# Expert SwiGLU: earlier reading of each tile's destination rows through a staging buffer, and a reordered x1 load in the combine stage

A Trainium2 kernel in raw Bass, reviewed for correctness before it was run.

## The reference

~~~python
import numpy as np
import jax
import jax.numpy as jnp
def _softmax(x, axis=-1):
    return jax.nn.softmax(x, axis=axis)
def _gelu(x):
    return jax.nn.gelu(x, approximate=True)
def _silu(x):
    return jax.nn.silu(x)
def _sigmoid(x):
    return jax.nn.sigmoid(x)
def _layernorm(x, axis=-1, eps=1e-05):
    m = jnp.mean(x, axis=axis, keepdims=True)
    v = jnp.var(x, axis=axis, keepdims=True)
    return (x - m) / jnp.sqrt(v + eps)
def _scatter_add(tgt, idx, src, axis=0):
    return tgt.at[idx].add(src)
def _segment_sum(src, seg, n):
    return jax.ops.segment_sum(src, seg, n)
kernel_name = 'mk_sandwich_d1_jaxref_r4_2f2326'
def setup_inputs(seed: int=0):
    np.random.seed(seed)
    _w = jnp.asarray
    def _L0_attn_setup():
        import jax, jax.numpy as jnp
        import numpy as np
        from jax import lax
        SHIFT = 1
        GAMMA = 0.25
        def q_shift_1d(x, shift=SHIFT, gamma=GAMMA):
            B, T, C = x.shape
            c1 = int(C * gamma)
            c2 = int(C * gamma * 2)
            fwd = jnp.pad(x[:, :T - shift, :c1], ((0, 0), (shift, 0), (0, 0)))
            bwd = jnp.pad(x[:, shift:, c1:c2], ((0, 0), (0, shift), (0, 0)))
            return jnp.concatenate([fwd, bwd, x[:, :, c2:]], axis=-1)
        def wkv_scan(w, u, k, v):
            B, T, C = k.shape
            ew = jnp.exp(w)
            def step(carry, kv):
                a, b = carry
                kt, vt = kv
                eku = jnp.exp(u + kt)
                out = (a + eku * vt) / (b + eku)
                ek = jnp.exp(kt)
                return ((a * ew + ek * vt, b * ew + ek), out)
            k_t = jnp.moveaxis(k, 1, 0)
            v_t = jnp.moveaxis(v, 1, 0)
            init = (jnp.zeros((B, C), k.dtype), jnp.zeros((B, C), k.dtype))
            _, ys = lax.scan(step, init, (k_t, v_t))
            return jnp.moveaxis(ys, 0, 1)
        key = jax.random.key(seed)
        ks = jax.random.split(key, 10)
        B, T, C = (8, 1024, 256)
        s = 1.0 / np.sqrt(C)
        return {'x': jax.random.normal(ks[0], (B, T, C), jnp.float32), 'Wk': jax.random.normal(ks[1], (C, C), jnp.float32) * s, 'Wv': jax.random.normal(ks[2], (C, C), jnp.float32) * s, 'Wr': jax.random.normal(ks[3], (C, C), jnp.float32) * s, 'Wo': jax.random.normal(ks[4], (C, C), jnp.float32) * s, 'spatial_decay': jax.random.normal(ks[5], (C,), jnp.float32), 'spatial_first': jax.random.normal(ks[6], (C,), jnp.float32), 'mix_k': jax.random.uniform(ks[7], (C,), jnp.float32), 'mix_v': jax.random.uniform(ks[8], (C,), jnp.float32), 'mix_r': jax.random.uniform(ks[9], (C,), jnp.float32)}
    _L0_attn_in = _L0_attn_setup()
    def _L0_ffn_setup():
        import jax, jax.numpy as jnp
        import numpy as np
        DIM = 256
        INTER = 256
        E = 8
        TOPK = 2
        ROUTE_SCALE = 1.0
        SHARED_INTER = 512
        B, S = (4, 512)
        def _moe_forward(x, gate_w, gate_b, w1, b1, w3, b3, w2, b2, ws1, bs1, ws3, bs3, ws2, bs2):
            Bq, Sq, D = x.shape
            xt = x.reshape(-1, D)
            logits = (xt @ gate_w.T + gate_b).astype(jnp.float32)
            scores = jax.nn.softmax(logits, axis=-1)
            top_w, top_i = jax.lax.top_k(scores, TOPK)
            weights = (top_w * ROUTE_SCALE).astype(x.dtype)
            gate_dense = jnp.sum(jax.nn.one_hot(top_i, E, dtype=x.dtype) * weights[..., None], axis=1)
            def expert(w1e, b1e, w3e, b3e, w2e, b2e):
                h = jax.nn.silu(xt @ w1e.T + b1e) * (xt @ w3e.T + b3e)
                return h @ w2e.T + b2e
            outs = jax.vmap(expert)(w1, b1, w3, b3, w2, b2)
            y = jnp.einsum('etd,te->td', outs, gate_dense)
            z = jax.nn.silu(xt @ ws1.T + bs1) * (xt @ ws3.T + bs3) @ ws2.T + bs2
            return (y + z).reshape(Bq, Sq, D)
        key = jax.random.key(seed)
        ks = jax.random.split(key, 10)
        def w(k, shape, scale=0.02):
            return jax.random.normal(k, shape, jnp.float32) * scale
        return {'x': jax.random.normal(ks[0], (B, S, DIM), jnp.float32), 'gate_w': w(ks[1], (E, DIM)), 'gate_b': jnp.zeros((E,), jnp.float32), 'w1': w(ks[2], (E, INTER, DIM)), 'b1': jnp.zeros((E, INTER), jnp.float32), 'w3': w(ks[3], (E, INTER, DIM)), 'b3': jnp.zeros((E, INTER), jnp.float32), 'w2': w(ks[4], (E, DIM, INTER)), 'b2': jnp.zeros((E, DIM), jnp.float32), 'ws1': w(ks[5], (SHARED_INTER, DIM)), 'bs1': jnp.zeros((SHARED_INTER,), jnp.float32), 'ws3': w(ks[6], (SHARED_INTER, DIM)), 'bs3': jnp.zeros((SHARED_INTER,), jnp.float32), 'ws2': w(ks[7], (DIM, SHARED_INTER)), 'bs2': jnp.zeros((DIM,), jnp.float32)}
    _L0_ffn_in = _L0_ffn_setup()
    _d = {'L0_attn_x': _L0_attn_in['x'], 'L0_attn_Wk': _L0_attn_in['Wk'], 'L0_attn_Wv': _L0_attn_in['Wv'], 'L0_attn_Wr': _L0_attn_in['Wr'], 'L0_attn_Wo': _L0_attn_in['Wo'], 'L0_attn_spatial_decay': _L0_attn_in['spatial_decay'], 'L0_attn_spatial_first': _L0_attn_in['spatial_first'], 'L0_attn_mix_k': _L0_attn_in['mix_k'], 'L0_attn_mix_v': _L0_attn_in['mix_v'], 'L0_attn_mix_r': _L0_attn_in['mix_r'], 'L0_ffn_gate_w': _L0_ffn_in['gate_w'], 'L0_ffn_gate_b': _L0_ffn_in['gate_b'], 'L0_ffn_w1': _L0_ffn_in['w1'], 'L0_ffn_b1': _L0_ffn_in['b1'], 'L0_ffn_w3': _L0_ffn_in['w3'], 'L0_ffn_b3': _L0_ffn_in['b3'], 'L0_ffn_w2': _L0_ffn_in['w2'], 'L0_ffn_b2': _L0_ffn_in['b2'], 'L0_ffn_ws1': _L0_ffn_in['ws1'], 'L0_ffn_bs1': _L0_ffn_in['bs1'], 'L0_ffn_ws3': _L0_ffn_in['ws3'], 'L0_ffn_bs3': _L0_ffn_in['bs3'], 'L0_ffn_ws2': _L0_ffn_in['ws2'], 'L0_ffn_bs2': _L0_ffn_in['bs2']}
    _x0 = _d['L0_attn_x']
    _d['L0_attn_x'] = jax.random.normal(jax.random.fold_in(jax.random.key(seed), 1), (16, 512, 256), dtype=_x0.dtype)
    del _x0
    return _d
def reference(L0_attn_x, L0_attn_Wk, L0_attn_Wv, L0_attn_Wr, L0_attn_Wo, L0_attn_spatial_decay, L0_attn_spatial_first, L0_attn_mix_k, L0_attn_mix_v, L0_attn_mix_r, L0_ffn_gate_w, L0_ffn_gate_b, L0_ffn_w1, L0_ffn_b1, L0_ffn_w3, L0_ffn_b3, L0_ffn_w2, L0_ffn_b2, L0_ffn_ws1, L0_ffn_bs1, L0_ffn_ws3, L0_ffn_bs3, L0_ffn_ws2, L0_ffn_bs2):
    def _L0_attn_ref(x, Wk, Wv, Wr, Wo, spatial_decay, spatial_first, mix_k, mix_v, mix_r):
        import jax, jax.numpy as jnp
        import numpy as np
        from jax import lax
        SHIFT = 1
        GAMMA = 0.25
        def q_shift_1d(x, shift=SHIFT, gamma=GAMMA):
            B, T, C = x.shape
            c1 = int(C * gamma)
            c2 = int(C * gamma * 2)
            fwd = jnp.pad(x[:, :T - shift, :c1], ((0, 0), (shift, 0), (0, 0)))
            bwd = jnp.pad(x[:, shift:, c1:c2], ((0, 0), (0, shift), (0, 0)))
            return jnp.concatenate([fwd, bwd, x[:, :, c2:]], axis=-1)
        def wkv_scan(w, u, k, v):
            B, T, C = k.shape
            ew = jnp.exp(w)
            def step(carry, kv):
                a, b = carry
                kt, vt = kv
                eku = jnp.exp(u + kt)
                out = (a + eku * vt) / (b + eku)
                ek = jnp.exp(kt)
                return ((a * ew + ek * vt, b * ew + ek), out)
            k_t = jnp.moveaxis(k, 1, 0)
            v_t = jnp.moveaxis(v, 1, 0)
            init = (jnp.zeros((B, C), k.dtype), jnp.zeros((B, C), k.dtype))
            _, ys = lax.scan(step, init, (k_t, v_t))
            return jnp.moveaxis(ys, 0, 1)
        B, T, C = x.shape
        xx = q_shift_1d(x)
        xk = x * mix_k + xx * (1.0 - mix_k)
        xv = x * mix_v + xx * (1.0 - mix_v)
        xr = x * mix_r + xx * (1.0 - mix_r)
        k = jnp.einsum('btc,oc->bto', xk, Wk)
        v = jnp.einsum('btc,oc->bto', xv, Wv)
        r = jnp.einsum('btc,oc->bto', xr, Wr)
        sr = jax.nn.sigmoid(r)
        wkv_out = wkv_scan(spatial_decay / T, spatial_first / T, k, v)
        return jnp.einsum('btc,oc->bto', sr * wkv_out, Wo)
    def _L0_ffn_ref(x, gate_w, gate_b, w1, b1, w3, b3, w2, b2, ws1, bs1, ws3, bs3, ws2, bs2):
        import jax, jax.numpy as jnp
        import numpy as np
        DIM = 256
        INTER = 256
        E = 8
        TOPK = 2
        ROUTE_SCALE = 1.0
        SHARED_INTER = 512
        B, S = (4, 512)
        def _moe_forward(x, gate_w, gate_b, w1, b1, w3, b3, w2, b2, ws1, bs1, ws3, bs3, ws2, bs2):
            Bq, Sq, D = x.shape
            xt = x.reshape(-1, D)
            logits = (xt @ gate_w.T + gate_b).astype(jnp.float32)
            scores = jax.nn.softmax(logits, axis=-1)
            top_w, top_i = jax.lax.top_k(scores, TOPK)
            weights = (top_w * ROUTE_SCALE).astype(x.dtype)
            gate_dense = jnp.sum(jax.nn.one_hot(top_i, E, dtype=x.dtype) * weights[..., None], axis=1)
            def expert(w1e, b1e, w3e, b3e, w2e, b2e):
                h = jax.nn.silu(xt @ w1e.T + b1e) * (xt @ w3e.T + b3e)
                return h @ w2e.T + b2e
            outs = jax.vmap(expert)(w1, b1, w3, b3, w2, b2)
            y = jnp.einsum('etd,te->td', outs, gate_dense)
            z = jax.nn.silu(xt @ ws1.T + bs1) * (xt @ ws3.T + bs3) @ ws2.T + bs2
            return (y + z).reshape(Bq, Sq, D)
        return _moe_forward(x, gate_w, gate_b, w1, b1, w3, b3, w2, b2, ws1, bs1, ws3, bs3, ws2, bs2)
    x = L0_attn_x
    x = x + _layernorm(_L0_attn_ref(_layernorm(x, axis=-1), L0_attn_Wk, L0_attn_Wv, L0_attn_Wr, L0_attn_Wo, L0_attn_spatial_decay, L0_attn_spatial_first, L0_attn_mix_k, L0_attn_mix_v, L0_attn_mix_r), axis=-1)
    x = x + _layernorm(_L0_ffn_ref(_layernorm(x, axis=-1), L0_ffn_gate_w, L0_ffn_gate_b, L0_ffn_w1, L0_ffn_b1, L0_ffn_w3, L0_ffn_b3, L0_ffn_w2, L0_ffn_b2, L0_ffn_ws1, L0_ffn_bs1, L0_ffn_ws3, L0_ffn_bs3, L0_ffn_ws2, L0_ffn_bs2), axis=-1)
    return x
_drawn_inputs = setup_inputs
def setup_inputs(seed=0):
    import zlib
    import numpy as np
    out = dict(_drawn_inputs(seed))
    spreads = {'L0_ffn_gate_b': (0.0, 0.1),
     'L0_ffn_b1': (0.0, 0.8),
     'L0_ffn_b3': (0.0, 0.8),
     'L0_ffn_b2': (0.0, 0.1),
     'L0_ffn_bs1': (0.0, 0.1),
     'L0_ffn_bs3': (0.0, 0.1),
     'L0_ffn_bs2': (0.0, 0.1)}
    factors = {'L0_attn_spatial_first': 200.0}
    for name, (base, spread) in spreads.items():
        noise = np.random.default_rng([zlib.crc32(name.encode()), seed]).standard_normal(out[name].shape)
        drawn = base * np.exp(spread * noise) if base else spread * noise
        out[name] = jnp.asarray(drawn.astype(out[name].dtype))
    for name, factor in factors.items():
        out[name] = (out[name] * factor).astype(out[name].dtype)
    return out
~~~

## The kernel before

This version passed the check below.

Parts that the change does not touch are left out, as marked.

~~~python
from contextlib import ExitStack
import concourse.bass as bass
from concourse import mybir
F32 = mybir.dt.float32
F32R = mybir.dt.float32r
ALU = mybir.AluOpType
ACT = mybir.ActivationFunctionType
P = 128
EPS = 1e-5
NOBODY = 1e9
def inside(s, n):
    return not isinstance(s, int) or 0 <= s < n
def wait(eng, sem, count):
    if not isinstance(count, int) or count > 0:
        eng.wait_ge(sem, count)
def hold(pool, scratch, held, step, *waits):
    for sem, count in waits:
        wait(pool, sem, count)
    wait(pool, held, step)
    pool.tensor_tensor(scratch[:, 0:1], scratch[:, 1:2], scratch[:, 1:2], ALU.add).then_inc(held, 1)
SCALES = 4
HALF, PER_ROW, EPSILON, MINUS_HALF = range(4)
# ... lines 23 to 50 left out
def time_mix(nc, x, attn_w, mix, decay, first, ident, x1_dram, xf_dram, slots_x):
    SEQS, T, C = x.shape
    SUBS = T // P
    ROW = slots_x.shape[1]
    CC = C // P
    SHIFTED = C // 4
    assert CC == 2 and SUBS == 4 and 2 * SHIFTED == P and T == 512 and SEQS % 2 == 0
    K, V, R = range(3)
    HERE, SHIFT, REST = range(3)
    with ExitStack() as ctx:
        def sb(name, shape, dt=F32):
            return ctx.enter_context(nc.sbuf_tensor(name, shape, dt))
        def psum(name, shape):
            return ctx.enter_context(nc.psum_tensor(name, shape, F32))
        def sem(name):
            return ctx.enter_context(nc.semaphore(name))
# ... lines 67 to 156 left out
        LOOP = (4, SEQS - 2)
# ... lines 158 to 256 left out
        def _(act):
# ... lines 258 to 260 left out
            def exps(s, c):
# ... lines 262 to 265 left out
                act.activation(ek[c][:, :], k_ps[c][:, :], ACT.Exp).then_inc(exps_ready, 1)
                act.activation(eku[c][:, :], k_ps[c][:, :], ACT.Exp, bias=u[:, c:c + 1]).then_inc(exps_ready, 1)
                act.activation(er[c][:, :], r_ps[c][:, :], ACT.Exp, scale=-1.0).then_inc(exps_ready, 1)
            def high(s, p):
# ... lines 270 to 288 left out
        def _(dve):
# ... lines 290 to 298 left out
            dve.wait_ge(consts_in, 64)
            dve.tensor_scalar(u[:, :], first_c[:, :], 1.0 / T, None, ALU.mult).then_inc(u_ready, 1)
            dve.tensor_scalar(unmix[:, :, :], mix_c[:, :, :], -1.0, 1.0, ALU.mult, ALU.add).then_inc(mixes_ready, 1)
            dve.wait_ge(mixes_ready, 1)
            dve.tensor_tensor(both[:, :, :], mix_c[:, :, :], unmix[:, :, :], ALU.add).then_inc(mixes_ready, 1)
            dve.wait_ge(mixes_ready, 2)
            dve.wait_ge(w_in, 16)
# ... lines 306 to 311 left out
            dve.tensor_copy(w_hi[:, :, :, :], w_mixed[:, :, :, :])
            dve.tensor_copy(wo_hi[:, :, :], w_raw[:, 3, :, :]).then_inc(mixed_ready, 1)
            dve.wait_ge(mixed_ready, 2)
            dve.tensor_tensor(w_lo[:, :, :, :], w_mixed[:, :, :, :], w_hi[:, :, :, :].bitcast(F32), ALU.subtract)
# ... lines 316 to 328 left out
            def moments_x(s, p):
                if inside(s, SEQS):
                    dve.wait_ge(x_loaded[p], landed(s, p))
                    moments(LN_X, s, p, x_in[p])
            def normalise_x(s, p):
                if inside(s, SEQS):
                    wait(dve, turned, s)
                    normalise(LN_X, s, p, xn, x_in[p]).then_inc(xn_ready, 1)
            def low(s, p):
                if inside(s, SEQS):
                    dve.wait_ge(zhi_ready, s + 1)
                    dve.tensor_tensor(z_lo[p][:, :, :], turn_ps[:, :, :], z_hi[p][:, :, :].bitcast(F32),
                                      ALU.subtract).then_inc(zlo_ready, 1)
            def scans(s, c):
                if not inside(s, SEQS):
                    return
                dve.wait_ge(exps_ready, 6 * s + 3 * c + 2)
                dve.tensor_tensor(ekv[c][:, :], ek[c][:, :], v_ps[c][:, :], ALU.mult).then_inc(ekv_ready, 1)
                dve.tensor_tensor(num[c][:, :], eku[c][:, :], v_ps[c][:, :], ALU.mult).then_inc(v_used, 1)
                wait(dve, bd_ready, 2 * s + c - 1)
                dve.tensor_tensor_scan(b_sum[c][:, 1:T + 1], ew[:, c:c + 1].to_broadcast([P, T]), ek[c][:, :],
                                       0.0, ALU.mult, ALU.add)
                dve.wait_ge(ekv_ready, 2 * s + c + 1)
                dve.tensor_tensor_scan(a_sum[c][:, 1:T + 1], ew[:, c:c + 1].to_broadcast([P, T]), ekv[c][:, :],
                                       0.0, ALU.mult, ALU.add).then_inc(scans_ready, 1)
            def gate(s, c):
                if not inside(s, SEQS):
# ... lines 356 to 358 left out
                dve.scalar_tensor_tensor(out=den[c][:, :], in0=er[c][:, :], scalar=1.0, in1=den[c][:, :],
                                         op0=ALU.add, op1=ALU.mult).then_inc(den_ready, 1)
                dve.wait_ge(den_ready, 2 * s + c + 1)
                dve.reciprocal(den[c][:, :], den[c][:, :]).then_inc(rec_ready, 1)
                dve.wait_ge(rec_ready, 2 * s + c + 1)
                wait(dve, glo_ready, 2 * s + c - 1)
                dve.tensor_tensor(g[c][:, :], num[c][:, :], den[c][:, :], ALU.mult).then_inc(g_ready, 1)
            def moments_o(s, p):
                if inside(s, SEQS):
# ... lines 368 to 377 left out
            def normalise_x1(s, p):
                if inside(s, SEQS):
                    wait(dve, xf_stored[p], landed(s - 2, p))
                    normalise(LN_X1, s, p, xf[p], x1[p]).then_inc(xf_ready, 1)
            def body(i, par):
                moments_x(i + 1, 1 - par)
# ... lines 384 to 395 left out
        def _(pool):
# ... lines 397 to 406 left out
            def running_sums(s, c):
# ... lines 408 to 411 left out
                wait(pool, g_ready, 2 * s + c - 1)
                pool.tensor_tensor(den[c][:, :], b_sum[c][:, 0:T], eku[c][:, :], ALU.add).then_inc(bd_ready, 1)
            def g_low(s, p, c):
                if not inside(s, SEQS):
# ... lines 416 to 419 left out
            def add_x(s, p):
                if not inside(s, SEQS):
                    return
                pool.wait_ge(on_ready, s + 1)
                pool.wait_ge(res_loaded[p], landed(s, p))
                wait(pool, x1_stored[p], landed(s - 2, p))
                wait(pool, xf_ready, s - 1)
                pool.tensor_tensor(x1[p][:, :, :], on[:, :, :], x_res[p][:, :, :], ALU.add).then_inc(x1_ready, 1)
            def body(i, par):
                inverse_std(LN_X, i + 1, 1 - par)
# ... lines 430 to 437 left out
def swiglu(nc, name, tiles, parts, src, dst, weights, biases, ident, route=None, expert_of=None):
    C = dst.shape[1]
    ROW = src.shape[1]
    CC, SUBS = C // P, 4
    T = SUBS * P
    INNER = parts * P
    W13, W2 = 2 * CC * INNER, parts * C
    WSETS = 2 if expert_of is not None else 1
    E = 8
    with ExitStack() as ctx:
        def sb(label, shape, dt=F32):
            return ctx.enter_context(nc.sbuf_tensor(f"{name}_{label}", shape, dt))
        def psum(label, shape):
            return ctx.enter_context(nc.psum_tensor(f"{name}_{label}", shape, F32))
        def sem(label):
            return ctx.enter_context(nc.semaphore(f"{name}_{label}"))
        eye = sb("eye", [P, P])
        w_raw = [sb(f"w_raw{p}", [P, W13 + W2]) for p in range(WSETS)]
        w13_hi = [sb(f"w13_hi{p}", [P, 2, CC, INNER], F32R) for p in range(WSETS)]
        w13_lo = [sb(f"w13_lo{p}", [P, 2, CC, INNER], F32R) for p in range(WSETS)]
        w2_hi = [sb(f"w2_hi{p}", [P, parts, C], F32R) for p in range(WSETS)]
        w2_lo = [sb(f"w2_lo{p}", [P, parts, C], F32R) for p in range(WSETS)]
        bias = [sb(f"bias{p}", [P, 2, parts]) for p in range(WSETS)]
        x_in = [sb(f"x_in{p}", [P, SUBS, ROW]) for p in range(2)]
        z_hi = [sb(f"z_hi{p}", [P, CC, T], F32R) for p in range(2)]
        z_lo = [sb(f"z_lo{p}", [P, CC, T], F32R) for p in range(2)]
        act_h = [sb(f"act_h{p}", [P, T]) for p in range(2)]
        h = [sb(f"h{p}", [P, T]) for p in range(2)]
        h_hi = [sb(f"h_hi{p}", [P, parts, T], F32R) for p in range(2)]
        h_lo = [sb(f"h_lo{p}", [P, parts, T], F32R) for p in range(2)]
        y = [sb(f"y{p}", [P, SUBS, C]) for p in range(2)]
        if expert_of is not None:
            row_at = [[sb(f"row_at{p}{j}", [P, 1], mybir.dt.uint32) for j in range(SUBS)] for p in range(2)]
            scratch = sb("scratch", [P, 2])
        turn_ps = psum("turn_ps", [P, CC, T])
        h1_ps = [psum(f"h1_ps{p}", [P, T]) for p in range(2)]
        h3_ps = [psum(f"h3_ps{p}", [P, T]) for p in range(2)]
        y_ps = psum("y_ps", [P, SUBS, C])
        if route:
            gw = sb("gw", [P, CC, E])
            gw_hi = sb("gw_hi", [P, CC, E], F32R)
            gw_lo = sb("gw_lo", [P, CC, E], F32R)
            gb = sb("gb", [P, E])
            logits_ps = turn_ps[:, 0, 0:SUBS * E].rearrange("p (j e) -> p j e", e=E)
        eye_in = sem("eye_in")
        w_loaded = [sem(f"w_loaded{p}") for p in range(WSETS)]
        bias_loaded = [sem(f"bias_loaded{p}") for p in range(WSETS)]
        w13_high = sem("w13_high")
        w13_split = sem("w13_split")
        w2_high = sem("w2_high")
        w2_split = sem("w2_split")
        x_loaded = [sem(f"x_loaded{p}") for p in range(2)]
        turned = sem("turned")
        zhi_ready = sem("zhi_ready")
        zlo_ready = sem("zlo_ready")
        h13_done = sem("h13_done")
        silu_ready = sem("silu_ready")
        h_ready = sem("h_ready")
        hhi_ready = sem("hhi_ready")
        hlo_ready = sem("hlo_ready")
        y_done = sem("y_done")
        y_read = sem("y_read")
        y_stored = [sem(f"y_stored{p}") for p in range(2)]
        Y_DMAS = 1 if expert_of is None else SUBS
        rows_read = sem("rows_read")
        scratch_ready = sem("scratch_ready")
        held = sem("held")
        if route:
            gw_in = sem("gw_in")
            gw_ready = sem("gw_ready")
            logits_done = sem("logits_done")
            logits_read = sem("logits_read")
        block = ctx.enter_context(nc.Block())
        LOOP = (4, tiles - 2)
        def words(ap):
            return ap.bitcast(F32)
        def rows(dram, i):
            return dram[bass.ds(i * T, T), :].rearrange("(j p) c -> p j c", p=P)
        @block.sync
        def _(sp):
            sp.dma_start(eye[:, :], ident).then_inc(eye_in, 16)
            if route:
                sp.dma_start(gw[:, :, :], route["w"]).then_inc(gw_in, 16)
                sp.dma_start(gb[:, :], route["b"].to_broadcast([P, E])).then_inc(gw_in, 16)
            if expert_of is None:
                sp.dma_start(w_raw[0][:, :], weights).then_inc(w_loaded[0], 16)
                sp.dma_start(bias[0][:, :, :], biases).then_inc(bias_loaded[0], 16)
            def expert(n):
                return sp.value_load(expert_of[0:1, bass.ds(n, 1)], min_val=0, max_val=E - 1)
            def body(i, par):
                n = i + 2
                if inside(n, tiles):
                    wait(sp, turned, n - 1)
                    if expert_of is not None:
                        wait(sp, rows_read, n - 1)
                    sp.dma_start(x_in[par][:, :, :], rows(src, n)).then_inc(x_loaded[par], 16)
                if expert_of is not None and inside(n, tiles):
                    e = expert(n)
                    wait(sp, w2_split, n - 1)
                    sp.dma_start(w_raw[par][:, :], weights[:, bass.ds(e * (W13 + W2), W13 + W2)])\
                        .then_inc(w_loaded[par], 16)
                n = i + 1
                if expert_of is not None and inside(n, tiles):
                    p = 1 - par
                    e = expert(n)
                    wait(sp, h_ready, (n - 1) * parts)
                    sp.dma_start(bias[p][:, :, :], biases[bass.ds(e, 1), :, :, :]
                                 .rearrange("a p b c -> p (a b) c")).then_inc(bias_loaded[p], 16)
                s = i - 1
                if expert_of is None and inside(s, tiles):
                    sp.wait_ge(y_read, s + 1)
                    sp.dma_start(rows(dst, s), y[1 - par][:, :, :]).then_inc(y_stored[1 - par], 16)
            steps(sp, body, -2, *LOOP, tiles + 1)
            for p in range(2):
                sp.wait_ge(y_stored[p], 16 * Y_DMAS * (tiles // 2))
        @block.tensor
        def _(pe):
            pe.wait_ge(eye_in, 16)
            def turn(s, p):
                if not inside(s, tiles):
                    return
                pe.wait_ge(x_loaded[p], landed(s, p))
                wait(pe, zlo_ready, s)
                if route:
                    wait(pe, logits_read, s)
                for c in range(CC):
                    for j in range(SUBS):
                        last = pe.transpose(turn_ps[:, c, j * P:(j + 1) * P],
                                            x_in[p][:, j, c * P:(c + 1) * P], eye[:, :])
                last.then_inc(turned, 1)
            def logits(s, p):
                if not inside(s, tiles):
                    return
# ... lines 571 to 573 left out
                for j in range(SUBS):
                    n = 0
                    for c in range(CC):
                        for a, w in ((z_hi, gw_hi), (z_lo, gw_hi), (z_hi, gw_lo)):
                            last = pe.matmul(logits_ps[:, j, :], a[p][:, c, j * P:(j + 1) * P], w[:, c, :],
                                             start=(n == 0), stop=(n == 5))
                            n += 1
                last.then_inc(logits_done, 1)
            def inner(s, p, q):
                if not inside(s, tiles):
                    return
                w = p % WSETS
                if q == 0:
                    pe.wait_ge(zlo_ready, s + 1)
                    if expert_of is not None:
                        pe.wait_ge(w13_split, s + 1)
                    elif isinstance(s, int) and s == 0:
                        pe.wait_ge(w13_split, 1)
                wait(pe, silu_ready, s * parts + q - 1)
                wait(pe, h_ready, s * parts + q - 1)
                for which, out in ((0, h1_ps[q % 2]), (1, h3_ps[q % 2])):
                    n = 0
# ... lines 596 to 601 left out
            def outer(s, p):
                if not inside(s, tiles):
                    return
                w = p % WSETS
                pe.wait_ge(hlo_ready, (s + 1) * parts)
                wait(pe, y_read, s)
                if expert_of is not None:
                    pe.wait_ge(w2_split, s + 1)
                elif isinstance(s, int) and s == 0:
                    pe.wait_ge(w2_split, 1)
                for j in range(SUBS):
                    n = 0
                    for q in range(parts):
                        for a, b in ((h_hi, w2_hi), (h_lo, w2_hi), (h_hi, w2_lo)):
                            last = pe.matmul(y_ps[:, j, :], a[p][:, q, j * P:(j + 1) * P], b[w][:, q, :],
                                             start=(n == 0), stop=(n == 3 * parts - 1))
                            n += 1
                last.then_inc(y_done, 1)
            def body(i, par):
                inner(i, par, 0)
# ... lines 622 to 627 left out
            steps(pe, body, -1, *LOOP, tiles + 1)
        def flat(w):
            return w.rearrange("p a b n -> p (a b n)") if len(w.shape) == 4 else w.rearrange("p a n -> p (a n)")
        @block.scalar
        def _(act):
            def high_w13(s, p):
                if not inside(s, tiles) or (expert_of is None and not (isinstance(s, int) and s == 0)):
                    return
                w = p % WSETS
                act.wait_ge(w_loaded[w], landed(s, p))
                wait(act, h13_done, (s - 1) * parts)
                act.activation(flat(w13_hi[w][:, :, :, :]), w_raw[w][:, 0:W13], ACT.Copy).then_inc(w13_high, 1)
            def high_w2(s, p):
                if not inside(s, tiles) or (expert_of is None and not (isinstance(s, int) and s == 0)):
                    return
                w = p % WSETS
                wait(act, y_done, s - 1)
                act.activation(flat(w2_hi[w][:, :, :]), w_raw[w][:, W13:W13 + W2], ACT.Copy).then_inc(w2_high, 1)
            def high(s, p):
                if not inside(s, tiles):
                    return
                act.wait_ge(turned, s + 1)
                wait(act, h13_done, (s - 1) * parts)
                if route:
                    wait(act, logits_done, s - 1)
                act.activation(z_hi[p][:, :, :], turn_ps[:, :, :], ACT.Copy).then_inc(zhi_ready, 1)
            def silu(s, p, q):
                if not inside(s, tiles):
                    return
                w = p % WSETS
                act.wait_ge(h13_done, s * parts + q + 1)
                if expert_of is not None:
                    act.wait_ge(bias_loaded[w], landed(s, p))
                elif isinstance(s, int) and s == 0:
                    act.wait_ge(bias_loaded[w], 16)
                wait(act, h_ready, s * parts + q - 1)
                act.activation(act_h[q % 2][:, :], h1_ps[q % 2][:, :], ACT.Silu, bias=bias[w][:, 0, q:q + 1])\
                    .then_inc(silu_ready, 1)
            def h_high(s, p, q):
                if not inside(s, tiles):
                    return
                act.wait_ge(h_ready, s * parts + q + 1)
                wait(act, y_done, s - 1)
                act.activation(h_hi[p][:, q, :], h[q % 2][:, :], ACT.Copy).then_inc(hhi_ready, 1)
            def body(i, par):
# ... lines 673 to 683 left out
        def _(dve):
# ... lines 685 to 690 left out
            def low(s, p):
                if inside(s, tiles):
                    dve.wait_ge(zhi_ready, s + 1)
                    dve.tensor_tensor(z_lo[p][:, :, :], turn_ps[:, :, :], words(z_hi[p][:, :, :]), ALU.subtract)\
                        .then_inc(zlo_ready, 1)
            def low_w13(s, p):
                if not inside(s, tiles) or (expert_of is None and not (isinstance(s, int) and s == 0)):
                    return
                w = p % WSETS
                dve.wait_ge(w13_high, s + 1)
                dve.tensor_tensor(flat(w13_lo[w][:, :, :, :]), w_raw[w][:, 0:W13],
                                  words(flat(w13_hi[w][:, :, :, :])), ALU.subtract).then_inc(w13_split, 1)
            def low_w2(s, p):
                if not inside(s, tiles) or (expert_of is None and not (isinstance(s, int) and s == 0)):
                    return
                w = p % WSETS
                dve.wait_ge(w2_high, s + 1)
                dve.tensor_tensor(flat(w2_lo[w][:, :, :]), w_raw[w][:, W13:W13 + W2],
                                  words(flat(w2_hi[w][:, :, :])), ALU.subtract).then_inc(w2_split, 1)
            def read_logits(s, p):
                if inside(s, tiles):
                    dve.wait_ge(logits_done, s + 1)
                    to = route["logits"][:, bass.ds(s * SUBS, SUBS), :]
                    dve.tensor_tensor(to, logits_ps, gb[:, None, :].to_broadcast([P, SUBS, E]), ALU.add)\
                        .then_inc(logits_read, 1)
            def product(s, p, q):
                if not inside(s, tiles):
                    return
                w = p % WSETS
                dve.wait_ge(silu_ready, s * parts + q + 1)
                wait(dve, hlo_ready, s * parts + q - 1)
                dve.scalar_tensor_tensor(out=h[q % 2][:, :], in0=h3_ps[q % 2][:, :], scalar=bias[w][:, 1, q:q + 1],
                                         in1=act_h[q % 2][:, :], op0=ALU.add, op1=ALU.mult).then_inc(h_ready, 1)
            def read_y(s, p):
                if inside(s, tiles):
                    dve.wait_ge(y_done, s + 1)
                    wait(dve, y_stored[p], landed(s - 2, p, Y_DMAS))
                    dve.tensor_copy(y[p][:, :, :], y_ps[:, :, :]).then_inc(y_read, 1)
            def read_rows(s, p):
                if expert_of is not None and inside(s, tiles):
                    dve.wait_ge(x_loaded[p], landed(s, p))
                    wait(dve, y_stored[p], landed(s - 2, p, Y_DMAS))
                    for j in range(SUBS):
                        last = dve.tensor_copy(row_at[p][j][:, :], x_in[p][:, j, C:C + 1])
                    last.then_inc(rows_read, 1)
            def body(i, par):
                product(i, par, 0)
                low_w13(i + 1, 1 - par)
                low(i + 1, 1 - par)
                read_y(i - 1, 1 - par)
                low_w2(i + 1, 1 - par)
                read_rows(i, par)
                for q in range(1, parts):
                    product(i, par, q)
                if route:
                    read_logits(i + 1, 1 - par)
            steps(dve, body, -1, *LOOP, tiles + 1)
        @block.gpsimd
        def _(pool):
            def h_low(s, p, q):
                if not inside(s, tiles):
                    return
                pool.wait_ge(hhi_ready, s * parts + q + 1)
                pool.tensor_tensor(h_lo[p][:, q, :], h[q % 2][:, :], words(h_hi[p][:, q, :]), ALU.subtract)\
                    .then_inc(hlo_ready, 1)
            def send(s, p):
                if expert_of is None or not inside(s, tiles):
                    return
                hold(pool, scratch, held, s, (y_read, s + 1), (rows_read, s + 1))
                for j in range(SUBS):
                    pool.indirect_dma_start(out=dst[:, :], out_offset=bass.IndirectOffsetOnAxis(ap=row_at[p][j][:, :], axis=0),
                                            in_=y[p][:, j, :], in_offset=None, bounds_check=dst.shape[0] - 1,
                                            oob_is_err=False).then_inc(y_stored[p], 16)
            if expert_of is not None:
                pool.memset(scratch[:, :], 0.0).then_inc(scratch_ready, 1)
                pool.wait_ge(scratch_ready, 1)
            def body(i, par):
                for q in range(parts):
                    h_low(i, par, q)
                send(i - 1, 1 - par)
            steps(pool, body, 0, *LOOP, tiles + 1)
def routing(nc, logits, gates, slot, expert_of, tri, ones, limits, rank_start, SLOT_TILE):
    _, NT, E = logits.shape
    TILES = expert_of.shape[1]
    STEPS = limits.shape[1]
    with ExitStack() as ctx:
        def sb(label, shape, dt=F32):
            return ctx.enter_context(nc.sbuf_tensor(f"r_{label}", shape, dt))
        def sem(label):
            return ctx.enter_context(nc.semaphore(f"r_{label}"))
        tri_s = sb("tri", [P, P])
        ones_s = sb("ones", [P, P])
        limits_s = sb("limits", [P, STEPS])
        start_s = sb("rank_start", [P, E])
        top = sb("top", [P, NT])
        prob = sb("prob", [P, NT, E])
        ge = sb("ge", [P, NT, E])
        rank = sb("rank", [P, NT, E])
        mask = sb("mask", [P, NT, E])
# ... lines 790 to 799 left out
        rank_ps = ctx.enter_context(nc.psum_tensor("r_rank_ps", [P, NT, E], F32))
        total_ps = ctx.enter_context(nc.psum_tensor("r_total_ps", [P, NT, E], F32))
# ... lines 802 to 809 left out
        def _(sp):
            sp.dma_start(tri_s[:, :], tri).then_inc(in_ready, 16)
            sp.dma_start(ones_s[:, :], ones).then_inc(in_ready, 16)
            sp.dma_start(limits_s[:, :], limits.to_broadcast([P, STEPS])).then_inc(in_ready, 16)
            sp.dma_start(start_s[:, :], rank_start.to_broadcast([P, E])).then_inc(in_ready, 16)
        @block.scalar
        def _(act):
# ... lines 817 to 827 left out
        def _(dve):
# ... lines 829 to 836 left out
            then(dve.tensor_reduce(top[:, :], logits[:, :, :], mybir.AxisListType.X, ALU.max))
            dve.tensor_tensor(prob[:, :, :], logits[:, :, :], wide(top), ALU.subtract).then_inc(shifted_ready, 1)
            dve.wait_ge(exp_ready, 1)
            then(dve.tensor_reduce(top[:, :], prob[:, :, :], mybir.AxisListType.X, ALU.add))
# ... lines 841 to 879 left out
def dispatch(nc, xf_dram, slot, numbers, slots_x):
    C = xf_dram.shape[1]
    NT = xf_dram.shape[0] // P
    SUBS = 4
    T = SUBS * P
    tiles = xf_dram.shape[0] // T
    with ExitStack() as ctx:
        def sem(label):
            return ctx.enter_context(nc.semaphore(f"d_{label}"))
        x_in = [[[ctx.enter_context(nc.sbuf_tensor(f"d_x_in{p}{j}{k}", [P, C + 1], F32)) for k in range(2)]
                 for j in range(SUBS)] for p in range(2)]
        row_no = ctx.enter_context(nc.sbuf_tensor("d_row_no", [P, NT, 2], F32))
        row_no_in = sem("row_no_in")
        at = [[[ctx.enter_context(nc.sbuf_tensor(f"d_at{p}{j}{k}", [P, 1], mybir.dt.uint32)) for k in range(2)]
               for j in range(SUBS)] for p in range(2)]
        scratch = ctx.enter_context(nc.sbuf_tensor("d_scratch", [P, 2], F32))
# ... lines 896 to 901 left out
        LOOP = (2, tiles)
        @block.sync
        def _(sp):
            sp.dma_start(row_no[:, :, :], numbers).then_inc(row_no_in, 16)
            def body(i, par):
                wait(sp, sent[par], landed(i - 2, par, 2 * SUBS))
                for j in range(SUBS):
                    for k in range(2):
                        sp.dma_start(x_in[par][j][k][:, 0:C], xf_dram[bass.ds(i * T + j * P, P), :])\
                            .then_inc(x_loaded[par], 16)
            steps(sp, body, 0, *LOOP, tiles)
        @block.vector
        def _(dve):
            dve.wait_ge(row_no_in, 16)
            def body(i, par):
                wait(dve, sent[par], landed(i - 2, par, 2 * SUBS))
                for j in range(SUBS):
                    for k in range(2):
# ... lines 920 to 924 left out
        def _(pool):
            pool.memset(scratch[:, :], 0.0).then_inc(scratch_ready, 1)
            pool.wait_ge(scratch_ready, 1)
            def body(i, par):
                hold(pool, scratch, held, i, (x_loaded[par], landed(i, par, 2 * SUBS)), (at_ready, i + 1))
                for j in range(SUBS):
                    for k in range(2):
                        pool.indirect_dma_start(out=slots_x[:, :], out_offset=bass.IndirectOffsetOnAxis(ap=at[par][j][k][:, :], axis=0),
                                                in_=x_in[par][j][k][:, :], in_offset=None).then_inc(sent[par], 16)
            steps(pool, body, 0, *LOOP, tiles)
            for p in range(2):
                pool.wait_ge(sent[p], landed(tiles - 2 + p, p, 2 * SUBS))
def combine(nc, x1_dram, shared, expert_y, gates, out_biases, ident, out):
    C = x1_dram.shape[1]
    SUBS = 4
    T = SUBS * P
    tiles = x1_dram.shape[0] // T
    G = gates["all"].shape[2]
    with ExitStack() as ctx:
        def sb(label, shape, dt=F32):
            return ctx.enter_context(nc.sbuf_tensor(f"c_{label}", shape, dt))
        def sem(label):
            return ctx.enter_context(nc.semaphore(f"c_{label}"))
# ... lines 948 to 964 left out
        gt_ps = [ctx.enter_context(nc.psum_tensor(f"c_gt_ps{p}", [P, T], F32)) for p in range(2)]
        b_ps = [ctx.enter_context(nc.psum_tensor(f"c_b_ps{p}", [P, SUBS, C], F32)) for p in range(2)]
# ... lines 967 to 984 left out
        LOOP = (4, tiles - 2)
        def rows(dram, i):
            return dram[bass.ds(i * T, T), :].rearrange("(j p) c -> p j c", p=P)
        @block.sync
        def _(sp):
            sp.dma_start(eye[:, :], ident).then_inc(consts_in, 16)
            sp.dma_start(b_out[:, :], out_biases).then_inc(consts_in, 16)
            def body(i, par):
                if inside(i, tiles):
                    wait(sp, sum_1, i - 1)
                    sp.dma_start(ys[par][:, :, :], rows(shared, i)).then_inc(loaded[par], 16)
                    sp.dma_start(ye[par][:, :, :, :], expert_y[bass.ds(i * (2 * T), 2 * T), :]
                                 .rearrange("(j p k) c -> p j k c", p=P, k=2)).then_inc(loaded[par], 16)
            steps(sp, body, 0, *LOOP, tiles)
            for p in range(2):
                sp.wait_ge(stored[p], 16 * (tiles // 2))
        @block.tensor
        def _(pe):
            pe.wait_ge(consts_in, 32)
            def turn(s, p):
                if not inside(s, tiles):
                    return
                pe.wait_ge(at_ready, s + 1)
                wait(pe, gt_ready, s - 1)
                for j in range(SUBS):
                    last = pe.transpose(gt_ps[p][0:G, j * P:(j + 1) * P], gates["now"][p][:, j, :], eye[:, :])
                last.then_inc(gt_turned, 1)
            def bias(s, p):
                if not inside(s, tiles):
                    return
                pe.wait_ge(gt_ready, s + 1)
                wait(pe, sum_b, s - 1)
                for j in range(SUBS):
                    last = pe.matmul(b_ps[p][:, j, :], gt[p][:, j * P:(j + 1) * P], b_out[:, :],
                                     start=True, stop=True)
                last.then_inc(b_done, 1)
            def body(i, par):
                turn(i, par)
                bias(i, par)
            steps(pe, body, 0, *LOOP, tiles)
        @block.scalar
        def _(act):
            def body(i, par):
                if inside(i, tiles):
                    wait(act, res_ready, i - 1)
                    act.dma_start(x1[par][:, :, :], rows(x1_dram, i)).then_inc(x1_loaded[par], 16)
                if inside(i, tiles):
                    act.wait_ge(gt_turned, i + 1)
                    wait(act, b_done, i - 1)
                    act.activation(gt[par][:, :], gt_ps[par][0:G, :], ACT.Copy).then_inc(gt_ready, 1)
                s = i - 2
                if inside(s, tiles):
                    act.wait_ge(res_ready, s + 1)
                    act.dma_start(rows(out, s), res[par][:, :, :]).then_inc(stored[par], 16)
            steps(act, body, 0, *LOOP, tiles + 2)
        @block.vector
        def _(dve):
            def fetch(s, p):
                if not inside(s, tiles):
                    return
                wait(dve, gt_turned, s - 1)
                for k in range(2):
                    dve.tensor_copy(gate_now[p][:, k, :], gates[k][:, bass.ds(s * SUBS, SUBS)])
                dve.tensor_copy(gates["now"][p][:, :, :], gates["all"][:, bass.ds(s * SUBS, SUBS), :])\
                    .then_inc(at_ready, 1)
            def add(s, p):
                if not inside(s, tiles):
                    return
                dve.wait_ge(b_done, s + 1)
                dve.wait_ge(loaded[p], landed(s, p, 2))
                dve.tensor_tensor(acc[p][:, :, :], b_ps[p][:, :, :], ys[p][:, :, :], ALU.add).then_inc(sum_b, 1)
                dve.wait_ge(sum_b, s + 1)
                dve.wait_ge(at_ready, s + 1)
                for k, done in ((0, sum_0), (1, sum_1)):
                    for j in range(SUBS):
                        last = dve.scalar_tensor_tensor(out=acc[p][:, j, :], in0=ye[p][:, j, k, :],
                                                        scalar=gate_now[p][:, k, j:j + 1], in1=acc[p][:, j, :],
                                                        op0=ALU.mult, op1=ALU.add)
                    last.then_inc(done, 1)
                    dve.wait_ge(done, s + 1)
                for j in range(SUBS):
                    last = dve.bn_stats(stats[p][:, j, :], acc[p][:, j, :])
                last.then_inc(stats_ready, 1)
            def finish(s, p):
                if not inside(s, tiles):
                    return
                dve.wait_ge(rstd_ready, s + 1)
                wait(dve, res_ready, s - 1)
                for j in range(SUBS):
                    last = dve.tensor_scalar(normal[p][:, j, :], acc[p][:, j, :], mean[p][:, j:j + 1],
# ... lines 1075 to 1082 left out
        def _(pool):
# ... lines 1084 to 1090 left out
            def add_x1(s, p):
                if not inside(s, tiles):
                    return
                pool.wait_ge(normed, s + 1)
                wait(pool, stored[p], landed(s - 2, p))
                pool.wait_ge(x1_loaded[p], landed(s, p))
                pool.tensor_tensor(res[p][:, :, :], normal[p][:, :, :], x1[p][:, :, :], ALU.add).then_inc(res_ready, 1)
            def body(i, par):
                inverse_std(i, par)
                add_x1(i - 1, 1 - par)
            steps(pool, body, 0, *LOOP, tiles + 1)
SLOT_TILE = 512
def sandwich(nc, x, attn_w, mix, decay, first, ident, tri, ones, limits, rank_start, ffn_w, expert_biases,
             shared_biases, gate_w, gate_b, out_biases, numbers, out):
    B, T, C = x.shape
    TOKENS = B * T
    E = gate_w.shape[2]
    EXPERTS_W = 6 * C * (C // P) // 2
    MAX_TILES = (2 * TOKENS + E * (SLOT_TILE - 1)) // SLOT_TILE
    TILES = MAX_TILES + MAX_TILES % 2
    COLS = ffn_w.shape[1]
    x1_dram = nc.dram_tensor("x1_dram", (B, T, C), F32, kind="Internal").ap()
    xf_dram = nc.dram_tensor("xf_dram", (B, T, C), F32, kind="Internal").ap()
    slots_x = nc.dram_tensor("slots_x", (TILES * SLOT_TILE, C + 1), F32, kind="Internal").ap()
    expert_y = nc.dram_tensor("expert_y", (2 * TOKENS, C), F32, kind="Internal").ap()
    shared_y = nc.dram_tensor("shared_y", (TOKENS, C), F32, kind="Internal").ap()
    tokens = "b t c -> (b t) c"
    time_mix(nc, x, attn_w, mix, decay, first, ident, x1_dram, xf_dram, slots_x)
    with ExitStack() as ctx:
        def sb(label, shape, dt=F32):
            return ctx.enter_context(nc.sbuf_tensor(label, shape, dt))
        NT = TOKENS // P
# ... lines 1123 to 1136 left out
def kernel(**inputs):
# ... lines 1138 to 1174 left out
    for name in arrays:
        a = arrays[name] = _np.ascontiguousarray(arrays[name])
        args[name] = nc.dram_tensor(name, a.shape, _mybir.dt.from_np(a.dtype), kind="ExternalInput").ap()
    args["out"] = nc.dram_tensor("out", arrays["x"].shape, _mybir.dt.float32, kind="ExternalOutput").ap()
# ... lines 1179 to 1182 left out
~~~

## The change

In the expert pass the last column of each input tile holds the output row numbers. The change reads that column one step earlier, into a small staging tile `row_next`, so that `x_in` is released sooner and the sync queue can prefetch the next tile. A later step, `keep_rows`, moves the numbers into the `row_at` tiles once the scatter two tiles back has landed, and the scatter then waits on `rows_kept`. In the combine stage the scalar engine evacuates the transposed gates before it issues the x1 load.

~~~diff
--- before.py
+++ after.py
@@ -466,8 +466,9 @@
         h_hi = [sb(f"h_hi{p}", [P, parts, T], F32R) for p in range(2)]
         h_lo = [sb(f"h_lo{p}", [P, parts, T], F32R) for p in range(2)]
         y = [sb(f"y{p}", [P, SUBS, C]) for p in range(2)]
         if expert_of is not None:
+            row_next = [sb(f"row_next{p}", [P, SUBS], mybir.dt.uint32) for p in range(2)]
             row_at = [[sb(f"row_at{p}{j}", [P, 1], mybir.dt.uint32) for j in range(SUBS)] for p in range(2)]
             scratch = sb("scratch", [P, 2])
         turn_ps = psum("turn_ps", [P, CC, T])
         h1_ps = [psum(f"h1_ps{p}", [P, T]) for p in range(2)]
@@ -499,8 +500,9 @@
         y_read = sem("y_read")
         y_stored = [sem(f"y_stored{p}") for p in range(2)]
         Y_DMAS = 1 if expert_of is None else SUBS
         rows_read = sem("rows_read")
+        rows_kept = sem("rows_kept")
         scratch_ready = sem("scratch_ready")
         held = sem("held")
         if route:
             gw_in = sem("gw_in")
@@ -728,19 +730,65 @@
                     dve.tensor_copy(y[p][:, :, :], y_ps[:, :, :]).then_inc(y_read, 1)
             def read_rows(s, p):
                 if expert_of is not None and inside(s, tiles):
                     dve.wait_ge(x_loaded[p], landed(s, p))
+                    wait(dve, rows_kept, s - 1)
+                    dve.tensor_copy(row_next[p][:, :], x_in[p][:, :, C]).then_inc(rows_read, 1)
+            def keep_rows(s, p):
+                if expert_of is not None and inside(s, tiles):
+                    dve.wait_ge(rows_read, s + 1)
+                    wait(dve, y_stored[p], landed(s - 2, p, Y_DMAS))
+                    for j in range(SUBS):
+                        last = dve.tensor_copy(row_at[p][j][:, :], row_next[p][:, j:j + 1])
+                    last.then_inc(rows_kept, 1)
+            def low_w13(s, p):
+                if not inside(s, tiles) or (expert_of is None and not (isinstance(s, int) and s == 0)):
+                    return
+                w = p % WSETS
+                dve.wait_ge(w13_high, s + 1)
+                dve.tensor_tensor(flat(w13_lo[w][:, :, :, :]), w_raw[w][:, 0:W13],
+                                  words(flat(w13_hi[w][:, :, :, :])), ALU.subtract).then_inc(w13_split, 1)
+            def low_w2(s, p):
+                if not inside(s, tiles) or (expert_of is None and not (isinstance(s, int) and s == 0)):
+                    return
+                w = p % WSETS
+                dve.wait_ge(w2_high, s + 1)
+                dve.tensor_tensor(flat(w2_lo[w][:, :, :]), w_raw[w][:, W13:W13 + W2],
+                                  words(flat(w2_hi[w][:, :, :])), ALU.subtract).then_inc(w2_split, 1)
+            def read_logits(s, p):
+                if inside(s, tiles):
+                    dve.wait_ge(logits_done, s + 1)
+                    to = route["logits"][:, bass.ds(s * SUBS, SUBS), :]
+                    dve.tensor_tensor(to, logits_ps, gb[:, None, :].to_broadcast([P, SUBS, E]), ALU.add)\
+                        .then_inc(logits_read, 1)
+            def product(s, p, q):
+                if not inside(s, tiles):
+                    return
+                w = p % WSETS
+                dve.wait_ge(silu_ready, s * parts + q + 1)
+                wait(dve, hlo_ready, s * parts + q - 1)
+                dve.scalar_tensor_tensor(out=h[q % 2][:, :], in0=h3_ps[q % 2][:, :], scalar=bias[w][:, 1, q:q + 1],
+                                         in1=act_h[q % 2][:, :], op0=ALU.add, op1=ALU.mult).then_inc(h_ready, 1)
+            def read_y(s, p):
+                if inside(s, tiles):
+                    dve.wait_ge(y_done, s + 1)
+                    wait(dve, y_stored[p], landed(s - 2, p, Y_DMAS))
+                    dve.tensor_copy(y[p][:, :, :], y_ps[:, :, :]).then_inc(y_read, 1)
+            def read_rows(s, p):
+                if expert_of is not None and inside(s, tiles):
+                    dve.wait_ge(x_loaded[p], landed(s, p))
                     wait(dve, y_stored[p], landed(s - 2, p, Y_DMAS))
                     for j in range(SUBS):
                         last = dve.tensor_copy(row_at[p][j][:, :], x_in[p][:, j, C:C + 1])
                     last.then_inc(rows_read, 1)
             def body(i, par):
                 product(i, par, 0)
+                read_rows(i + 1, 1 - par)
                 low_w13(i + 1, 1 - par)
                 low(i + 1, 1 - par)
                 read_y(i - 1, 1 - par)
                 low_w2(i + 1, 1 - par)
-                read_rows(i, par)
+                keep_rows(i, par)
                 for q in range(1, parts):
                     product(i, par, q)
                 if route:
                     read_logits(i + 1, 1 - par)
@@ -755,9 +803,9 @@
                     .then_inc(hlo_ready, 1)
             def send(s, p):
                 if expert_of is None or not inside(s, tiles):
                     return
-                hold(pool, scratch, held, s, (y_read, s + 1), (rows_read, s + 1))
+                hold(pool, scratch, held, s, (y_read, s + 1), (rows_kept, s + 1))
                 for j in range(SUBS):
                     pool.indirect_dma_start(out=dst[:, :], out_offset=bass.IndirectOffsetOnAxis(ap=row_at[p][j][:, :], axis=0),
                                             in_=y[p][:, j, :], in_offset=None, bounds_check=dst.shape[0] - 1,
                                             oob_is_err=False).then_inc(y_stored[p], 16)
@@ -1025,14 +1073,14 @@
         @block.scalar
         def _(act):
             def body(i, par):
                 if inside(i, tiles):
-                    wait(act, res_ready, i - 1)
-                    act.dma_start(x1[par][:, :, :], rows(x1_dram, i)).then_inc(x1_loaded[par], 16)
-                if inside(i, tiles):
                     act.wait_ge(gt_turned, i + 1)
                     wait(act, b_done, i - 1)
                     act.activation(gt[par][:, :], gt_ps[par][0:G, :], ACT.Copy).then_inc(gt_ready, 1)
+                if inside(i, tiles):
+                    wait(act, res_ready, i - 1)
+                    act.dma_start(x1[par][:, :, :], rows(x1_dram, i)).then_inc(x1_loaded[par], 16)
                 s = i - 2
                 if inside(s, tiles):
                     act.wait_ge(res_ready, s + 1)
                     act.dma_start(rows(out, s), res[par][:, :, :]).then_inc(stored[par], 16)
~~~

## The check

The check is the build for the chip, then a run in the instruction-level simulator with its race detector on. The run must end, and the outputs must be finite and agree with the reference within bounds. The ways it can end:

A. it passes
B. a data race: two accesses to the same memory (SBUF, PSUM or DRAM) that nothing orders, a PSUM bank conflict among them
C. a semaphore race: a wait that different increments can meet, or an increment or clear that is not ordered with a wait and can change what the wait sees
D. deadlock or hang: instructions wait on each other for ever, whether the build finds the cycle, the simulator stops, or the run times out
E. NaN or inf turns up in an output or on the way
F. wrong values: finite, but they differ from the reference by more than the check allows
G. a read of memory that was never written or still holds another tile's data, or an access out of bounds
H. the build refuses the kernel: no space, an operand or instruction that the hardware rules do not allow, or a check of the builder such as low-precision accumulation
I. the chip stops the program with an error

## The review, before the run

**Which code runs.** The vector block now defines `read_rows` twice. The first definition fills `row_next` and waits on `rows_kept`. Below it, `low_w13`, `low_w2`, `read_logits`, `product` and `read_y` are repeated unchanged, and then the old `read_rows` is defined again. `body` looks the name up when `steps` calls it, so it gets the second definition. That one waits `wait(dve, y_stored[p], landed(s - 2, p, Y_DMAS))`, writes `row_at` directly and never touches `row_next`.

**Semaphore order in the expert pass (least trusted place).** `body` now calls `read_rows(i + 1, 1 - par)` right after `product(i, par, 0)`, ahead of `read_y(i - 1, 1 - par)`. By trip, with `Y_DMAS` = 4:
- i = -1: `read_rows(0, 0)` has a count of zero for `y_stored`, so there is no wait. `rows_read` becomes 1.
- i = 0: `read_rows(1, 1)` again has no `y_stored` wait. `rows_read` becomes 2. `keep_rows(0, 0)` finds `rows_read` >= 1 and runs.
- i = 1: `read_rows(2, 0)` waits for `y_stored[0]` >= `landed(0, 0, 4)` = 64, which means all four scatters of tile 0.

Those scatters come from `send(0)`, which holds on `(y_read, s + 1)`, that is `y_read` >= 1. The only increment that gives 1 is `read_y(0, 0)`, which stands later in the same vector trip i = 1. The vector queue is in order, so it waits on a result that depends on its own later instruction.

Pool cannot break the cycle. In its trip 1 it first runs `h_low(1, 1, 1)`, which needs `hhi_ready` >= 4. That needs `product(1, 1, 1)`, which also comes later in the blocked vector trip. No other engine increments `y_read`. With 40 expert tiles, trip 1 is always reached, in the static prologue before `LOOP`.

In the old order, `read_rows(i, par)` waited for tile i - 2. The vector engine had read that tile's output one trip earlier, so the wait was sound.

**Uninitialised read.** `keep_rows(0, 0)` at i = 0 copies `row_next[0]`, which nothing writes, over the correct `row_at[0]`. It executes before the blocked wait. The tile is uint32, so the copy makes no floating NaN. Its bytes probably lie where the shared pass kept data, since the shared tiles take about 111 KB and the expert tiles before `row_next` about 94 KB. These are raw `sbuf_tensor` allocations, so a refusal of this read is possible but less likely. The bad rows would spoil the scatter, but `send(0)` never issues.

**Checked and found safe.**
- `x_in` reuse: sync waits `turned` and `rows_read` >= n - 1 before it reloads, and the running `read_rows` still increments after its last copy.
- `row_at` written twice: `keep_rows` waits `rows_read` >= s + 1, so the second write is ordered after the first. Pool reads only after `rows_kept`.
- `rows_kept`: one increment per tile against `s + 1`, so the counts match.
- Shared pass: `expert_of is None` makes both row functions empty, and the repeated helpers are identical. It behaves as before.
- Space: `row_next` adds 16 bytes of data per partition per parity. One semaphore more still fits in the 256 on the core, of which some are reserved.
- PSUM banks and matmul groups are unchanged.
- Combine: the gate evacuation needs `gt_turned` and `b_done` of earlier work. The x1 load still waits `res_ready` >= i - 1 before it reuses its slot. No cycle is visible in the shown lines.
- Numerics: no arithmetic changes.

**Conclusion.** The run stalls in the expert pass at vector trip 1. The Trainium skill's "Debugging Trainium Hangs" names an unsatisfiable set of semaphore waits as a usual cause of a hang, and this is one.

Chances: A 1, B 2, C 1, D 82, E 2, F 2, G 9, H 1, I 0.

Forecast: D.

## The result

The version read memory that it had not written, or went out of bounds.

~~~text
RuntimeError: Attempt to read data for sbuf tensor ex_row_next0 (id: 216) accessed memory that's potentially conflicting with
  - sh_h_lo1 (line 449, 
~~~

## The repair

A later version passed the same check. Against the failing version:

~~~diff
--- before.py
+++ after.py
@@ -767,25 +767,18 @@
                 dve.wait_ge(silu_ready, s * parts + q + 1)
                 wait(dve, hlo_ready, s * parts + q - 1)
                 dve.scalar_tensor_tensor(out=h[q % 2][:, :], in0=h3_ps[q % 2][:, :], scalar=bias[w][:, 1, q:q + 1],
                                          in1=act_h[q % 2][:, :], op0=ALU.add, op1=ALU.mult).then_inc(h_ready, 1)
             def read_y(s, p):
                 if inside(s, tiles):
                     dve.wait_ge(y_done, s + 1)
                     wait(dve, y_stored[p], landed(s - 2, p, Y_DMAS))
                     dve.tensor_copy(y[p][:, :, :], y_ps[:, :, :]).then_inc(y_read, 1)
-            def read_rows(s, p):
-                if expert_of is not None and inside(s, tiles):
-                    dve.wait_ge(x_loaded[p], landed(s, p))
-                    wait(dve, y_stored[p], landed(s - 2, p, Y_DMAS))
-                    for j in range(SUBS):
-                        last = dve.tensor_copy(row_at[p][j][:, :], x_in[p][:, j, C:C + 1])
-                    last.then_inc(rows_read, 1)
             def body(i, par):
                 product(i, par, 0)
                 read_rows(i + 1, 1 - par)
                 low_w13(i + 1, 1 - par)
                 low(i + 1, 1 - par)
                 read_y(i - 1, 1 - par)
                 low_w2(i + 1, 1 - par)
                 keep_rows(i, par)
                 for q in range(1, parts):
@@ -1094,18 +1087,19 @@
                 for k in range(2):
                     dve.tensor_copy(gate_now[p][:, k, :], gates[k][:, bass.ds(s * SUBS, SUBS)])
                 dve.tensor_copy(gates["now"][p][:, :, :], gates["all"][:, bass.ds(s * SUBS, SUBS), :])\
                     .then_inc(at_ready, 1)
             def add(s, p):
                 if not inside(s, tiles):
                     return
                 dve.wait_ge(b_done, s + 1)
                 dve.wait_ge(loaded[p], landed(s, p, 2))
+                wait(dve, normed, s - 1)
                 dve.tensor_tensor(acc[p][:, :, :], b_ps[p][:, :, :], ys[p][:, :, :], ALU.add).then_inc(sum_b, 1)
                 dve.wait_ge(sum_b, s + 1)
                 dve.wait_ge(at_ready, s + 1)
                 for k, done in ((0, sum_0), (1, sum_1)):
                     for j in range(SUBS):
                         last = dve.scalar_tensor_tensor(out=acc[p][:, j, :], in0=ye[p][:, j, k, :],
                                                         scalar=gate_now[p][:, k, j:j + 1], in1=acc[p][:, j, :],
                                                         op0=ALU.mult, op1=ALU.add)
                     last.then_inc(done, 1)
~~~

## Which parts matter

Each of these was run through the same check:

- only the part of the repair at lines 776 to 782 (from `def read_rows(s, p):`) of the failing version: failed with a data race ("RaceCondition: Single-core race (core 0) / WRITE(c_acc0) without proper synchronization with prior op READ(c_acc0) which is DVE instruction #1601, but this WRITE is only synchronized with DVE instructions through #1596. / Prior Instruction I-6794 : DVE TensorScalarPtr wait:S[c_rstd_ready]>=1 out=[dt.float32@c_normal0_set:[[1024, 128], [1, 256]]] in=[dt.float32@c_acc0_set:[[1024, 128], [1, 256]], dt.float32@c_mean0_set:[[4, 128], [1, 1]], dt.float32@c_rstd0_set:[[4, 128], [1, 1]]] op0=AluOpType.subtract reverse0=False op1=AluOpType.mult reverse1=False app")
- only the part of the repair at lines 1103 to 1103 (from `dve.tensor_tensor(acc[p][:, :, :], b_ps[p][:, :, :], ys[p][:, :, :], A`) of the failing version: read memory that it had not written, or went out of bounds, as before

## Why

**The fault.** The vector block of the expert pass defines `read_rows` twice. The first definition is the only code that writes the new tile: `dve.tensor_copy(row_next[p][:, :], x_in[p][:, :, C])`. The second is the old body, which copies `x_in[p][:, j, C:C + 1]` into `row_at` and never touches `row_next`. Python binds the name to the last definition before `body` calls it, so no live line writes `row_next`. `keep_rows` still reads it: `dve.tensor_copy(row_at[p][j][:, :], row_next[p][:, j:j + 1])`.

**How the message comes about.** The vector trips start at -1.
- Trip -1 calls `read_rows(0, 0)`. The old body fills `row_at[0]` and raises `rows_read` to 1.
- Trip 0 calls `read_rows(1, 1)`, then `keep_rows(0, 0)`. Its `dve.wait_ge(rows_read, s + 1)` needs 1 and is met. Its `y_stored` wait is for tile -2, before the first tile.
- The copy then reads `row_next[0]`. The tool names this tile, `ex_row_next0`. It lists `sh_h_lo1`, a tile of the shared pass, as potentially conflicting memory, and the read is refused.

The semaphore is the trap: `rows_read` is incremented by a function that does not write what the waiter reads.

**A second consequence, not run.** In trip 1, `read_rows(2, 0)` comes right after `product(1, 1, 0)` and waits for the scatters of tile 0. `read_y(0, 0)`, whose increment `send(0)` needs, comes later in the same trip of the same in-order queue. The vector engine would wait for its own later instruction. The refused read in trip 0 stops the run before this.

**What the repair does.** Deleting the second `read_rows` makes the first one live. `row_next` is then written before `rows_read` rises. The new wait, `wait(dve, rows_kept, s - 1)`, also removes the circular wait: `read_rows(2, 0)` needs one increment, which `keep_rows(0, 0)` supplied in trip 0. This is a cure, not a silenced check. With only this part applied, the message about `ex_row_next0` is gone.

**The other line.** `wait(dve, normed, s - 1)` in the combine stage does not touch this fault: alone, it left the run failing as before. It repairs another fault that the deletion uncovers, the race on `c_acc0`.

The change caused that race too, by its reorder on the scalar engine. Before, the wait on `res_ready` >= i - 1 stood ahead of the gate copy of tile i. `add(i)` therefore inherited an order through `gt_ready` and `b_done`: `res_ready` >= i - 1 means `add_x1(i - 2)` is done, which had waited for `normed` and so for `finish(i - 2)`, the last reader of `acc[p]`. With the gate copy moved up, only `res_ready` >= i - 2 lies ahead of it, which covers `finish(i - 3)`. The added wait restores the lost order directly.

**Not settled.** The body that orders `add` and `finish`, and the line that increments `normed`, are left out, so the chain is read from the shown waits and the race message. The tool does not print the trip of the refused read; trip 0 follows from the code order.

## On a chip

Yes, by the code, though no chip run is shown. `keep_rows` would copy leftover bytes over the correct row numbers in `row_at`, and the expert pass would then stall at vector trip 1 on the circular wait, before any scatter used them. The checker is therefore objecting to a real fault, not only to a formality.

## The review in hindsight

The review found the cause: two definitions of `read_rows`, the second one live, and `row_next` never written. It even placed `keep_rows(0, 0)` in trip 0 and wrote "It executes before the blocked wait." It still chose D and gave G a chance of 9.

The step that went wrong is "These are raw `sbuf_tensor` allocations, so a refusal of this read is possible but less likely." That exemption was assumed; no line of the code supports it. The review had itself worked out that the bytes probably lay where the shared pass kept data, and the tool named `sh_h_lo1`. With no writer at all, the read was faulty whichever bytes lay there. Since trip 0 precedes trip 1, a run that refuses the read stops there before it can reach the blocked wait. The deadlock may be real, but no run reached it.

The combine stage was also passed too lightly. "The x1 load still waits `res_ready` >= i - 1 before it reuses its slot. No cycle is visible" checks the moved load's own slot and looks for a deadlock. It does not ask which later instructions had relied on that wait standing ahead of the gate copy. Following `gt_ready` and `b_done` to the write of `acc` in `add` would have shown the lost order, apart from the lines left out. The run with only the deletion applied found that race.

## What to carry to other kernels

After a helper is renamed or replaced inside a block, look for a second definition of the same name: the last one wins, and the semaphore it increments may no longer mean what its waiter assumes. For every new staging buffer, find the live line that writes it before the first read. When several faults are found, sort them by execution order before naming the first failure. When a wait is moved behind another instruction in one queue, follow that instruction's semaphore to every engine that had inherited the wait's order through it.
